# A change to a kernel

A Trainium2 kernel in raw Bass. Each change is traced through the code before it is run; then its result is given, and at the end why.

## The inputs

From the reference program:

~~~python
kernel_name = 'mk_seq_postln_d2_jaxref_r8_9a7290'
~~~

The reference program's inputs, by name, type and shape:

~~~text
L0_attn_hidden_states: float32 [8, 512, 128]
L0_attn_Wq: float32 [128, 1024]
L0_attn_Wk: float32 [128, 1024]
L0_attn_Wv: float32 [128, 1024]
L0_attn_Wo: float32 [1024, 128]
L0_attn_rel_bias_table: float32 [32, 16]
L0_ffn_gate_W: float32 [128, 8]
L0_ffn_gate_b: float32 [8]
L0_ffn_W1: float32 [8, 128, 256]
L0_ffn_b1: float32 [8, 256]
L0_ffn_W2: float32 [8, 256, 128]
L0_ffn_b2: float32 [8, 128]
L0_ffn_ln_gamma: float32 [128]
L0_ffn_ln_beta: float32 [128]
L1_attn_qkv_w: float32 [128, 384]
L1_attn_qkv_b: float32 [384]
L1_attn_qn_scale: float32 [8]
L1_attn_qn_bias: float32 [8]
L1_attn_kn_scale: float32 [8]
L1_attn_kn_bias: float32 [8]
L1_attn_ttt_gate: float32 [128, 512]
L1_attn_ttt_val: float32 [128, 512]
L1_attn_ttt_proj: float32 [512, 128]
L1_attn_proj_w: float32 [128, 128]
L1_attn_proj_b: float32 [128]
L1_ffn_norm_weight: float32 [128]
L1_ffn_router_weight: float32 [16, 128]
L1_ffn_router_bias: float32 [16]
L1_ffn_fc1_weight: float32 [16, 512, 128]
L1_ffn_fc1_bias: float32 [16, 512]
L1_ffn_fc2_weight: float32 [16, 128, 512]
L1_ffn_fc2_bias: float32 [16, 128]
~~~

## The kernel

This version passes the check below. Parts that the changes do not touch are left out, as marked.

~~~python
from contextlib import ExitStack
import math
import numpy as np
import concourse.bass as bass
from concourse import mybir
from concourse.alu_op_type import AluOpType as ALU
F32 = mybir.dt.float32
F32R = mybir.dt.float32r
BF16 = mybir.dt.bfloat16
I32 = mybir.dt.int32
U32 = mybir.dt.uint32
ACT = mybir.ActivationFunctionType
AX = mybir.AxisListType
P = 128
D = 128
BATCH, SEQ = 8, 512
N_TOK = BATCH * SEQ
TILES = N_TOK // P
# ... lines 19 to 32 left out
class Core:
# ... lines 34 to 37 left out
    def sem(self, name):
        self.n += 1
        self.semaphores.append(self.nc.alloc_semaphore(f"{name}_{self.n}"))
        return self.semaphores[-1]
# ... lines 42 to 45 left out
    def sb(self, stack, name, shape, dt=F32):
        self.n += 1
        return stack.enter_context(self.nc.sbuf_tensor(f"{name}_{self.n}", shape, dt))
# ... lines 49 to 51 left out
def prepare(core, ins, keep):
# ... lines 53 to 57 left out
    keep["x_in"] = x_in = core.sem("x_in")
    with ExitStack() as st:
# ... lines 60 to 64 left out
        names = ("b_in", "zeroed", "line_done", "line_copied", "line_out", "w_hi_ready")
        b_in, zeroed, line_done, line_copied, line_out, w_hi_ready = (core.sem(n) for n in names)
        w_in = [core.sem(f"w_in{i}") for i in range(3)]
# ... lines 68 to 79 left out
        def _(pool):
            pool.memset(ident[:, :], 0.0).then_inc(zeroed, 1)
            pool.wait_ge(zeroed, 1)
# ... lines 83 to 104 left out
def transpose_tokens(core, src, dst, ident):
    nc = core.nc
    with ExitStack() as st:
        bank = [core.ps(st, f"tt{i}", [P, 4, P]) for i in range(4)]
        turn_done, by_act, by_dve = core.sem("tt_done"), core.sem("tt_by_act"), core.sem("tt_by_dve")
# ... lines 110 to 128 left out
def transpose_parts(core, src, parts, ident):
    nc = core.nc
    hi, lo = parts
    with ExitStack() as st:
        bank = [core.ps(st, f"tp{i}", [P, 4, P]) for i in range(4)]
        turn_done, hi_ready, lo_ready = core.sem("tp_done"), core.sem("tp_hi"), core.sem("tp_lo")
# ... lines 135 to 155 left out
def attention(core, ins, keep):
# ... lines 157 to 161 left out
    PAIRS = HEADS // 2
    STEPS = PAIRS * BATCH
    GROUP = 4
    GW = GROUP * D_KV
    with ExitStack() as st:
# ... lines 167 to 184 left out
        (score_done, scored, exp_done, inv_ready, turn_done, turned_hi, turned_lo, ctx_done, ctx_ready,
         val_done, val_hi, val_lo, qk_done, qk_hi, qk_lo, staged, x_turned, x_hi, x_lo, sum_done, scaled_ready, added) = (core.sem(n) for n in names)
        block = st.enter_context(nc.Block())
        def steps_of(step):
            for s in range(STEPS + 2):
                step(s, s // PAIRS, s % PAIRS, s >= STEPS - PAIRS)
        bias_in, wo_in = [core.sem(f"bias_in{i}") for i in range(HEADS // 2)], core.sem("wo_in")
# ... lines 192 to 199 left out
        is_step = lambda s: 0 <= s < STEPS
        after = lambda s, n: s >= n
# ... lines 202 to 334 left out
        def _(act):
# ... lines 336 to 360 left out
            def exps(s, p, i, a):
                act.wait_ge(scored, 8 * s + 2 * i + a + 1)
                act.activation(prob[p][a][:, i, :], prob[p][a][:, i, :], ACT.Exp, bias=negmax[p][:, i, a:a + 1], scale=-1.0,
                               accum_out=total[p][:, i, a:a + 1]).then_inc(exp_done, 1)
# ... lines 365 to 402 left out
        def _(dve):
# ... lines 404 to 431 left out
            def scale_head(back, r, a):
# ... lines 433 to 436 left out
                dve.tensor_tensor(scaled[a][:, :, :], out_ps[:, :].rearrange("p (t d) -> p t d", t=QT),
                                  inv[r % 4][:, :, a:a + 1].to_broadcast([P, QT, D]), ALU.mult).then_inc(scaled_ready, 1)
# ... lines 439 to 480 left out
def layernorm(core, src, dst):
# ... lines 482 to 484 left out
    with ExitStack() as st:
# ... lines 486 to 488 left out
        summed, meaned, centred, last_centred, squared, var_ready, var_eps, std_ready, inv_ready, scaled = (core.sem("ln_" + n) for n in (
            "summed", "meaned", "centred", "last_centred", "squared", "var_ready", "var_eps", "std_ready", "inv_ready", "scaled"))
        block = st.enter_context(nc.Block())
        tiles = [slice(g * G, (g + 1) * G) for g in range(GROUPS)]
        wide = lambda v, g: v[:, tiles[g]].unsqueeze(2).to_broadcast([P, G, D])
        @block.vector
        def _(dve):
            for g in range(GROUPS):
                dve.tensor_reduce(tot[:, tiles[g]], src[:, tiles[g], :], AX.X, ALU.add).then_inc(summed, 1)
                dve.wait_ge(summed, g + 1)
# ... lines 499 to 546 left out
def gates_0(core, ins, keep):
    nc = core.nc
    xT, hot, top = keep["xT"], keep["hot"], keep["top"]
    with ExitStack() as st:
# ... lines 551 to 555 left out
        logits_done, did, exp_done, rank_ready = (core.sem(n) for n in ("logits_done", "did", "exp_done", "rank_ready"))
        block = st.enter_context(nc.Block())
        over = lambda v: v.unsqueeze(2).to_broadcast([P, TILES, E_0])
        along = lambda v: v[:, :].unsqueeze(1).to_broadcast([P, TILES, E_0])
# ... lines 560 to 576 left out
            def then(instruction):
                done[0] += 1
                instruction.then_inc(did, 1)
                dve.wait_ge(did, done[0])
# ... lines 581 to 601 left out
def places_0(core, keep):
# ... lines 603 to 605 left out
    with ExitStack() as st:
        ones, before = core.sb(st, "ones", [P, P]), core.sb(st, "before", [P, P])
# ... lines 608 to 619 left out
        ones_ready, const_ready, counted, did, tiled, weighed, turned_back = (core.sem(n) for n in (
            "ones_ready", "const_ready", "counted", "did", "tiled", "weighed", "turned_back"))
# ... lines 622 to 624 left out
        def _(pool):
# ... lines 626 to 637 left out
            for i in range(R):
                pool.wait_ge(tiled, i + 1)
                pool.tensor_tensor(what[i][:, :, 1, :], in_tile[i][:, :, :], top[:, i, :].unsqueeze(2).to_broadcast([P, TILES, S]),
                                   ALU.mult).then_inc(weighed, 1)
        @block.tensor
        def _(pe):
# ... lines 644 to 646 left out
            pe.matmul(total_ps[:, :, :, :].rearrange("p i t e -> p (i t e)"), ones[:, :],
                      hot[:, :, :, :].rearrange("p i t e -> p (i t e)"), start=True, stop=True).then_inc(counted, 1)
# ... lines 649 to 657 left out
        def _(dve):
            n = 0
            def then(instruction):
                nonlocal n
                n += 1
                instruction.then_inc(did, 1)
                dve.wait_ge(did, n)
            by_expert = lambda v: v[:, :, :, :].rearrange("p i t e -> p i e t")
            apart = lambda v: v[:, :, :].rearrange("p (i e) t -> p i e t", i=R)
            then(dve.memset(carry_t[:, :, 1:], 1.0))
            dve.wait_ge(counted, 1)
            then(dve.tensor_copy(apart(total), by_expert(total_ps)))
            dve.wait_ge(const_ready, CONSTS)
            then(dve.tensor_tensor_scan(flat(run[:, :, :]), flat(carry_t[:, :, :]), flat(total[:, :, :]), 0.0, ALU.mult, ALU.add))
            then(dve.tensor_scalar(groups_i[:, :, :], apart(run)[:, :, :, TILES - 1], float(PAIR * P - 1), None, ALU.add))
# ... lines 673 to 677 left out
            then(dve.scalar_tensor_tensor(slot[:, :, :], flat(base[:, :, :]).unsqueeze(2).to_broadcast([P, R * E_0, TILES]), float(PAIR * P),
                                          slot[:, :, :], ALU.mult, ALU.add))
            then(dve.tensor_tensor(apart(slot), apart(slot), by_expert(before_ps), ALU.add))
            then(dve.tensor_tensor(apart(slot), apart(slot), by_expert(hot), ALU.mult))
# ... lines 682 to 688 left out
            for i in range(R):
                then(dve.tensor_tensor(in_tile[i][:, :, :], high[:, i, :].unsqueeze(2).to_broadcast([P, TILES, S]),
                                       tile_no[:, :].unsqueeze(1).to_broadcast([P, TILES, S]), ALU.is_equal))
                dve.tensor_tensor(in_lane[i][:, :, :], low[:, i, :].unsqueeze(2).to_broadcast([P, TILES, P]),
                                  lane[:, :].unsqueeze(1).to_broadcast([P, TILES, P]), ALU.is_equal).then_inc(tiled, 1)
                if i:
                    dve.wait_ge(turned_back, 2 * i)
                dve.tensor_tensor(what[i][:, :, 0, :], in_tile[i][:, :, :], value[i].unsqueeze(2).to_broadcast([P, TILES, S]),
                                  ALU.mult).then_inc(turned_back, 1)
            for i in range(R):
                then(dve.tensor_tensor(owned[:, i, :, :], upto[:, i, :].unsqueeze(1).to_broadcast([P, K, E_0]),
                                       tile_no[:, 0:K].unsqueeze(2).to_broadcast([P, K, E_0]), ALU.is_le))
            then(dve.tensor_reduce(owner[:, :, :], owned[:, :, :, :], AX.X, ALU.add))
            then(dve.tensor_scalar(expert[:, :, :], owner[:, :, :], float(E_0 - 1), None, ALU.min))
# ... lines 703 to 707 left out
def experts_0(core, keep, i):
# ... lines 709 to 715 left out
    with ExitStack() as st:
# ... lines 717 to 724 left out
        (one_ready, ids_ready, x_turned, x_ready, rest_ready, h_done, hs_ready, h_turned, hT_ready, y_done, y_ready, row_ready) = (core.sem(n) for n in names)
        gathered, sent = [core.sem(f"gathered{j}") for j in range(RING)], [core.sem(f"sent{j}") for j in range(RING)]
# ... lines 727 to 822 left out
        def _(dve):
            if i == 0:
                dve.wait_ge(keep["w_in"], 96)
            def step(n, p):
                m, q = n - 1, (p - 1) % 2
                if live(m):
# ... lines 829 to 832 left out
                    dve.tensor_tensor(hs[q][:, :, :], h_ps[q][:, :].rearrange("p (g h) -> p g h", g=G),
                                      b1[:, bass.ds(e, 1), :].to_broadcast([P, G, H_0]), ALU.add).then_inc(hs_ready, 1)
                m, q, r = n - 3, (p - 1) % 2, (p - 3) % RING
                if live(m):
# ... lines 837 to 840 left out
                    dve.tensor_tensor(y[q][:, :, :], y_ps[q][:, 0:G * D].rearrange("p (g d) -> p g d", g=G),
                                      b2[:, bass.ds(e, 1), :].to_broadcast([P, G, D]), ALU.add).then_inc(y_ready, 1)
# ... lines 843 to 863 left out
def finish_0(core, keep, gamma, beta):
# ... lines 865 to 867 left out
    with ExitStack() as st:
# ... lines 869 to 872 left out
        did, finished = core.sem("fdid"), core.sem("finished")
        fetched = [core.sem(f"fetched{g}") for g in range(GROUPS)]
        centred, squared, var_ready, rooted, inv_ready = ([core.sem(f"{n}{i}") for i in range(2)] for n in (
# ... lines 876 to 878 left out
        by_token = lambda v, g: v[:, tiles[g]].unsqueeze(2).to_broadcast([P, G, D])
        along = lambda v, n: v[:, :].unsqueeze(1).to_broadcast([P, n, D])
# ... lines 881 to 888 left out
            def then(instruction):
                nonlocal n
                n += 1
                instruction.then_inc(did, 1)
                dve.wait_ge(did, n)
# ... lines 894 to 946 left out
def ffn_0(core, ins, keep):
# ... lines 948 to 952 left out
    with ExitStack() as st:
# ... lines 954 to 960 left out
        keep["w_in"], keep["x_out"] = w_in, x_out = core.sem("w_in"), core.sem("x_out")
        keep["gw"], keep["gb"], keep["g_in"] = gw, gb, g_in = core.sb(st, "gw", [P, E_0]), core.sb(st, "gb", [P, E_0]), core.sem("g_in")
# ... lines 963 to 989 left out
def qkv(core, ins, keep):
# ... lines 991 to 993 left out
    with ExitStack() as st:
# ... lines 995 to 1001 left out
        laid, mm_done, biased, squared, summed, rooted, did_a, did_b = (core.sem(n) for n in (
            "laid", "mm_done", "biased", "squared", "summed", "rooted", "did_a", "did_b"))
        eps_done, inv_ready, v_biased = (core.sem(n) for n in ("eps_done", "inv_ready", "v_biased"))
        v_done, v_copied = core.sem("v_done"), core.sem("v_copied")
        block = st.enter_context(nc.Block())
        group = lambda g: slice(g * G, (g + 1) * G)
        def finish(eng, g, did):
            heads = qk[:, group(g), :].rearrange("p t (h d) -> p (t h) d", d=HD)
            wide = lambda v: v[:, group(g), :].rearrange("p t h -> p (t h)").unsqueeze(2).to_broadcast([P, G * 2 * TTT_HEADS, HD])
            eng.wait_ge(inv_ready, g + 1)
            eng.tensor_tensor(heads, heads, wide(inv), ALU.mult).then_inc(did, 1)
            for k, (other, op) in enumerate(((scale, ALU.mult), (shift, ALU.add))):
                eng.wait_ge(did, 3 * (g // 2) + k + 1)
                eng.tensor_tensor(qk[:, group(g), :], qk[:, group(g), :], other[:, :].unsqueeze(1).to_broadcast([P, G, 2 * D]), op).then_inc(did, 1)
# ... lines 1016 to 1028 left out
        def _(dve):
            dve.wait_ge(p_in, 96)
            for g in range(GROUPS + 2):
# ... lines 1032 to 1042 left out
                if 0 <= k < GROUPS:
                    dve.wait_ge(squared, k + 1)
                    dve.tensor_reduce(norm[:, group(k), :], sq[k % 2][:, :, :].rearrange("p t (h d) -> p t h d", d=HD),
                                      AX.X, ALU.add).then_inc(summed, 1)
# ... lines 1047 to 1051 left out
        def _(act):
            for g in range(GROUPS + 1):
                if g < GROUPS:
                    act.wait_ge(biased, G * (g + 1))
                    if g >= 2:
                        act.wait_ge(summed, g - 1)
# ... lines 1058 to 1061 left out
                if g >= 1:
                    act.wait_ge(summed, g)
                    act.activation(norm[:, group(g - 1), :], norm[:, group(g - 1), :], ACT.Sqrt).then_inc(rooted, 1)
        @block.gpsimd
        def _(pool):
            pool.wait_ge(p_in, 96)
            for i, wide in enumerate((scale, shift, scale, shift)):
                half = wide[:, (i // 2) * D:(i // 2 + 1) * D].rearrange("p (h d) -> p h d", d=HD)
                pool.tensor_copy(half, small[:, i, :].unsqueeze(1).to_broadcast([P, TTT_HEADS, HD])).then_inc(laid, 1)
            pool.wait_ge(laid, 4)
            for g in range(GROUPS):
                pool.wait_ge(v_copied, g + 1)
                pool.tensor_tensor(v[:, group(g), :], v[:, group(g), :],
                                   b[:, 2 * D:].unsqueeze(1).to_broadcast([P, G, D]), ALU.add).then_inc(v_biased, 1)
# ... lines 1076 to 1079 left out
def ttt_grads(core, keep, grad_ps):
# ... lines 1081 to 1085 left out
    with ExitStack() as st:
        sb = lambda name, shape: [core.sb(st, f"{name}{i}", shape) for i in range(2)]
# ... lines 1088 to 1098 left out
        (kT_staged, k_staged, u_done, v_done, sg_ready, v_copied, s_ready, h_ready, c_ready, slope_ready, w_ready,
         h_turned, hT_ready, pred_done, dp_ready, dp_turned, dpT_ready, dh_done, du_ready, dv_ready,
         dwp_done, dwg_done, dwv_done, dpT_hi, w_hi, w_lo) = (core.sem(n) for n in names)
# ... lines 1102 to 1245 left out
def newton_schulz(core, keep, grad_ps):
# ... lines 1247 to 1251 left out
    assert NS_ITERS == 5
    with ExitStack() as st:
# ... lines 1254 to 1269 left out
        (copied, squared, totals, rooted, eps_done, inv_ready, turned, const_ready, updated,
         a_done, a_ready, t_ready, aa_done, b_ready, ba_done, ba_ready,
         a2_done, a2_ready, t2_ready, aa2_done, b2_ready, g_done, g_ready,
         x_done, xT_done, x_ready, xT_ready) = (core.sem(n) for n in names)
# ... lines 1274 to 1276 left out
        PAIRS = 2
        nth = lambda r, m: M * r + m + 1
        @block.scalar
        def _(act):
            for m in range(M):
                act.activation(first[m], x_ps[m], ACT.Copy, scale=grad_scale).then_inc(copied, 1)
            for m in range(M):
# ... lines 1284 to 1286 left out
                act.activation(sq[:, :], first[m], ACT.Square, accum_out=part[:, m:m + 1]).then_inc(squared, 1)
# ... lines 1288 to 1398 left out
def ttt_output(core, ins, keep):
    nc = core.nc
    x, qT, wpT = (keep[k] for k in ("x", "q_parts", "projT"))
    with ExitStack() as st:
# ... lines 1403 to 1405 left out
        w_hi, w_lo = core.sem("ow_hi"), core.sem("ow_lo")
# ... lines 1407 to 1412 left out
        p_in, fused, fuse_copied, biased, u_done, sg_ready, s_ready, h_ready, o_done, added = (core.sem(n) for n in (
# ... lines 1414 to 1420 left out
        def _(pool):
            pool.wait_ge(p_in, 32)
            pool.tensor_tensor(x[:, :, :], x[:, :, :], pb[:, :].unsqueeze(1).to_broadcast([P, TILES, D]), ALU.add).then_inc(biased, 1)
# ... lines 1424 to 1495 left out
def ttt_layer(core, ins, keep):
    nc = core.nc
    with ExitStack() as st:
# ... lines 1499 to 1502 left out
        w_in, ones_ready, proj_turned, proj_copied = (core.sem(n) for n in ("w_in", "ones_ready", "proj_turned", "proj_copied"))
        keep["qkv_w"], keep["qkv_b"] = core.sb(st, "qkv_w", [P, 3 * D]), core.sb(st, "qkv_b", [P, 3 * D])
        keep["small"] = core.sb(st, "small", [P, 4, HD])
        keep["p_in"] = p_in = core.sem("p_in")
# ... lines 1507 to 1546 left out
E_1, F_1 = 16, 512
FC = F_1 // P
# ... lines 1549 to 1553 left out
ACC_W = D + 4
def route_1(core, ins, keep):
    nc = core.nc
    x, xT, rows, by_expert, ident = (keep[k] for k in ("x", "xT", "rows", "by_expert", "ident"))
    with ExitStack() as st:
# ... lines 1559 to 1562 left out
        r_in, squared, summed, did, rooted, by_pool = (core.sem(n) for n in ("r_in", "squared", "summed", "did", "rooted", "by_pool"))
        with ExitStack() as ph:
# ... lines 1565 to 1571 left out
            def _(act):
                for g in range(4):
                    if g >= 2:
                        act.wait_ge(summed, g - 1)
# ... lines 1576 to 1578 left out
            def scale(eng, groups, did, n):
                for g in groups:
                    eng.tensor_tensor(xn[:, group(g), :], x[:, group(g), :], inv[:, group(g)].unsqueeze(2).to_broadcast([P, G, D]), ALU.mult).then_inc(did, 1)
                    n += 1
                    eng.wait_ge(did, n)
                    eng.tensor_tensor(xn[:, group(g), :], xn[:, group(g), :], nw[:, :].unsqueeze(1).to_broadcast([P, G, D]), ALU.mult).then_inc(did, 1)
# ... lines 1585 to 1587 left out
            @block.vector
            def _(dve):
                for g in range(4):
                    dve.wait_ge(squared, g + 1)
                    dve.tensor_reduce(ms[:, group(g)], sq[g % 2][:, :, :], AX.X, ALU.add).then_inc(summed, 1)
                dve.wait_ge(summed, 4)
                dve.tensor_scalar(ms[:, :], ms[:, :], 1.0 / D, LN_EPS, ALU.mult, ALU.add).then_inc(did, 1)
                dve.wait_ge(rooted, 1)
                dve.reciprocal(inv[:, :], ms[:, :]).then_inc(did, 1)
                dve.wait_ge(did, 2)
                dve.wait_ge(r_in, 16)
                scale(dve, range(0, 3), did, 2)
            @block.gpsimd
            def _(pool):
                pool.wait_ge(did, 2)
                pool.wait_ge(r_in, 16)
                scale(pool, range(3, 4), by_pool, 0)
        transpose_tokens(core, xn, xT, ident)
        rw, rwT = core.sb(st, "rw", [E_1, D]), core.sb(st, "rwT", [P, E_1])
        rb_col = core.sb(st, "rb_col", [E_1, 1])
        wide = core.sb(st, "wide", [E_1, CHUNKS, SEQ])
        m, r = core.sb(st, "m", [P, TILES]), core.sb(st, "r", [P, TILES])
        w = core.sb(st, "w", [P, TILES, E_1])
        turn_ps = core.ps(st, "turn_ps", [P, E_1])
        logit_ps = core.ps(st, "logit_ps", [P, TILES, E_1])
        wide_ps = [core.ps(st, f"wide_ps{i}", [E_1, SEQ]) for i in range(2)]
        w_in, turned, copied, logits_done, wide_done, wide_ready, spread, did2, exp_done = (core.sem(n) for n in (
            "w_in", "turned", "copied", "logits_done", "wide_done", "wide_ready", "spread", "did2", "exp_done"))
        block = st.enter_context(nc.Block())
        @block.sync
        def _(sp):
            sp.dma_start(rw[:, :], ins["L1_ffn_router_weight"]).then_inc(w_in, 16)
            sp.dma_start(rb_col[:, :], ins["L1_ffn_router_bias"].rearrange("(e a) -> e a", a=1)).then_inc(w_in, 16)
            for c in range(CHUNKS):
                sp.wait_ge(wide_ready, c + 1)
                sp.dma_start(by_expert[c * E_1:(c + 1) * E_1, :], wide[:, c, :]).then_inc(spread, 16)
            sp.wait_ge(spread, 16 * CHUNKS)
        @block.tensor
        def _(pe):
            pe.wait_ge(w_in, 32)
            pe.transpose(turn_ps[:, :], rw[:, :], ident[0:E_1, 0:E_1]).then_inc(turned, 1)
            pe.wait_ge(copied, 1)
            for c in range(CHUNKS + 1):
                if c < CHUNKS:
                    if c >= 2:
                        pe.wait_ge(wide_ready, c - 1)
                    pe.matmul(wide_ps[c % 2][:, :], rwT[:, :], xT[:, c * SEQ:(c + 1) * SEQ], start=True, stop=True).then_inc(wide_done, 1)
                if c >= 1:
                    pe.wait_ge(wide_ready, c)
                    for k in range(4):
                        mm = pe.transpose(logit_ps[:, 4 * (c - 1) + k, :], wide[:, c - 1, k * P:(k + 1) * P], ident[0:E_1, 0:E_1])
            mm.then_inc(logits_done, 1)
        @block.scalar
        def _(act):
            act.wait_ge(turned, 1)
            act.copy(rwT[:, :], turn_ps[:, :]).then_inc(copied, 1)
            for c in range(CHUNKS):
                act.wait_ge(wide_done, c + 1)
                act.activation(wide[:, c, :], wide_ps[c % 2][:, :], ACT.Identity, bias=rb_col[:, 0:1]).then_inc(wide_ready, 1)
            act.wait_ge(did2, 2)
            act.activation(w[:, :, :], w[:, :, :], ACT.Exp).then_inc(exp_done, 1)
        @block.vector
        def _(dve):
            done = [0]
            def then(instruction):
                done[0] += 1
                instruction.then_inc(did2, 1)
                dve.wait_ge(did2, done[0])
            over = lambda v: v[:, :].unsqueeze(2).to_broadcast([P, TILES, E_1])
            dve.wait_ge(logits_done, 1)
            then(dve.tensor_reduce(m[:, :], logit_ps[:, :, :], AX.X, ALU.max))
            then(dve.tensor_tensor(w[:, :, :], logit_ps[:, :, :], over(m), ALU.subtract))
            dve.wait_ge(exp_done, 1)
            then(dve.tensor_reduce(m[:, :], w[:, :, :], AX.X, ALU.add))
            then(dve.reciprocal(r[:, :], m[:, :]))
            then(dve.tensor_tensor(rows[:, :, D:ROW_W], w[:, :, :], over(r), ALU.mult))
def choose_1(core, ins, keep):
    nc = core.nc
    by_expert, slots, ident = keep["by_expert"], keep["slots"], keep["ident"]
    BITS = 31
# ... lines 1668 to 1683 stand in the diff
            block = ph.enter_context(nc.Block())
            @block.sync
            def _(sp):
                sp.dma_start(b1_rows[:, :], ins["L1_ffn_fc1_bias"].rearrange("e (c p) -> (e c) p", p=P)).then_inc(b1_in, 16)
                sp.dma_start(keep["rows_dram"].rearrange("(t p) w -> p t w", p=P), rows[:, :, :]).then_inc(rows_out, 16)
                for e in range(W_RING):
                    sp.dma_start(keep["ew1"][e][:, :, :], ins["L1_ffn_fc1_weight"][e, :, :].rearrange("(c p) d -> p c d", p=P)).then_inc(w_in[e], 16)
                    sp.dma_start(keep["ew2"][e][:, :], ins["L1_ffn_fc2_weight"][e, :, :]).then_inc(w_in[e], 16)
                sp.dma_start(b2_all[:, :], ins["L1_ffn_fc2_bias"].rearrange("e d -> (e d)").partition_broadcast(P)).then_inc(b2_in, 16)
            @block.scalar
            def _(act):
                act.wait_ge(b_turned, 1)
                act.copy(b1_all[:, :], b_ps[:, :]).then_inc(b_ready, 1)
# ... lines 1697 to 1705 stand in the diff
                def then(instruction):
                    nonlocal n
                    n += 1
                    instruction.then_inc(did, 1)
                    dve.wait_ge(did, n)
# ... lines 1711 to 1745 stand in the diff
        sel_total = core.sb(st, "sel_total", [P, 1])
        slot_i, hi_i, lo_i = i32("slot_i", [P, SEQ]), i32("hi_i", [P, SEQ]), i32("lo_i", [P, SEQ])
        hi, lo = core.sb(st, "hi", [P, SEQ]), core.sb(st, "lo", [P, SEQ])
        digits = core.sb(st, "digits", [P, 2, TILES, E_1])
        digit_ps = [core.ps(st, f"digit_ps{i}", [P, 4, P]) for i in range(2)]
        before_ready, sel_did, offs_done, turned, digits_ready = (core.sem(n) for n in ("before_ready", "sel_did", "offs_done", "turned", "digits_ready"))
        ones_ready = core.sem("ones_ready")
        with ExitStack() as ph:
            block = ph.enter_context(nc.Block())
            @block.gpsimd
            def _(pool):
                pool.affine_select(out=before[:, :], in_=same[:, :], compare_op=ALU.is_gt, fill=0.0, base=0,
                                   pattern=[[1, P]], channel_multiplier=-1).then_inc(before_ready, 1)
                pool.memset(ones[:, :], 1.0).then_inc(ones_ready, 1)
            @block.vector
            def _(dve):
                n = 0
                def then(instruction):
                    nonlocal n
                    n += 1
                    instruction.then_inc(sel_did, 1)
                    dve.wait_ge(sel_did, n)
                t = fixed[:, :].bitcast(F32)
                then(dve.tensor_scalar(above[:, :], by_expert[:, :], t, 0.0, ALU.is_gt, ALU.add, accum_out=totals[:, 0:1]))
                then(dve.tensor_scalar(level[:, :], by_expert[:, :], t, 0.0, ALU.is_equal, ALU.add, accum_out=totals[:, 1:2]))
                dve.wait_ge(ones_ready, 1)
                then(dve.tensor_tensor_scan(run[:, :], ones[:, :], level[:, :], 0.0, ALU.mult, ALU.add))
                dve.wait_ge(offs_done, 1)
                then(dve.tensor_scalar(room[:, 0:1], sum_ps[:, 1:2], -1.0, float(CAP), ALU.mult, ALU.add))
                then(dve.tensor_tensor(room[:, 1:2], room[:, 0:1], sum_ps[:, 2:3], ALU.subtract))
                then(dve.scalar_tensor_tensor(level[:, :], run[:, :], room[:, 1:2], level[:, :], ALU.is_le, ALU.mult))
                then(dve.tensor_tensor(above[:, :], above[:, :], level[:, :], ALU.add))
                then(dve.tensor_tensor_scan(run[:, :], ones[:, :], above[:, :], 0.0, ALU.mult, ALU.add))
                then(dve.tensor_copy(sel_total[:, :], run[:, SEQ - 1:SEQ]))
                dve.wait_ge(offs_done, 2)
                then(dve.tensor_copy(offset[:, :], sum_ps[:, 3:4]))
                then(dve.scalar_tensor_tensor(run[:, :], run[:, :], offset[:, :], above[:, :], ALU.add, ALU.mult))
                then(dve.tensor_scalar(slot_i[:, :], run[:, :], -1.0, None, ALU.add))
                then(dve.tensor_single_scalar(hi_i[:, :], slot_i[:, :], 4, ALU.arith_shift_right))
                then(dve.tensor_single_scalar(lo_i[:, :], slot_i[:, :], 15, ALU.bitwise_and))
                then(dve.tensor_copy(hi[:, :], hi_i[:, :]))
                then(dve.tensor_copy(lo[:, :], lo_i[:, :]))
                for i in range(2):
                    dve.wait_ge(turned, i + 1)
                    dve.tensor_copy(digits[:, i, :, :].rearrange("p (s c) e -> p c s e", c=4),
                                    digit_ps[i][:, :, :].rearrange("p c (s e) -> p c s e", e=E_1)).then_inc(digits_ready, 1)
            @block.tensor
            def _(pe):
                pe.wait_ge(before_ready, 1)
                pe.wait_ge(sel_did, 2)
                pe.matmul(sum_ps[:, 1:2], same[:, :], totals[:, 0:1], start=True, stop=True)
                pe.matmul(sum_ps[:, 2:3], before[:, :], totals[:, 1:2], start=True, stop=True).then_inc(offs_done, 1)
                pe.wait_ge(sel_did, 9)
                pe.matmul(sum_ps[:, 3:4], before[:, :], sel_total[:, :], start=True, stop=True).then_inc(offs_done, 1)
                for i, src in enumerate((hi, lo)):
                    pe.wait_ge(sel_did, 15 + i)
                    for c in range(4):
                        mm = pe.transpose(digit_ps[i][:, c, :], src[:, c * P:(c + 1) * P], ident[:, :])
                    mm.then_inc(turned, 1)
        G = 8
        H = [core.sb(st, f"H{i}", [P, G, E_1, 16]) for i in range(2)]
        L = [core.sb(st, f"L{i}", [P, G, E_1, 16]) for i in range(2)]
        nums, token = core.sb(st, "nums", [P, 16]), core.sb(st, "token", [P, TILES])
        diag, mod8, pair = core.sb(st, "diag", [P, 8]), core.sb(st, "mod8", [P, 8]), core.sb(st, "pair", [P, 16])
        p_i, p_hi = i32("p_i", [P, 16]), i32("p_hi", [P, 16])
        found = [core.sb(st, f"found{g}", [P, 8, 16]) for g in range(2)]
        index = [core.sb(st, f"index{g}", [P, 16]) for g in range(2)]
        spread = [core.sb(st, f"spread{g}", [P, 8, 16]) for g in range(2)]
        token_ps = [core.ps(st, f"token_ps{g}", [P, 8, 16]) for g in range(2)]
        slot_ps = core.ps(st, "slot_ps", [P, E_1 * HALVES])
        tables, h_ready, l_ready, weighed, part_done, slots_done, masks = (core.sem(n) for n in (
            "tables", "h_ready", "l_ready", "weighed", "part_done", "slots_done", "masks"))
        block = st.enter_context(nc.Block())
        ROUNDS = TILES // G
        nums_wide = nums[:, :].unsqueeze(1).to_broadcast([P, G * E_1, 16])
        @block.gpsimd
        def _(pool):
            pool.iota(nums[:, :], pattern=[[1, 16]], base=0, channel_multiplier=0, allow_small_or_imprecise_dtypes=True).then_inc(tables, 1)
            pool.iota(token[:, :], pattern=[[P, TILES]], base=0, channel_multiplier=1, allow_small_or_imprecise_dtypes=True).then_inc(tables, 1)
            pool.iota(p_i[:, :], pattern=[[0, 16]], base=0, channel_multiplier=1).then_inc(tables, 1)
# ... lines 1826 to 1835 left out
        def _(dve):
            dve.wait_ge(tables, 3)
            n = 0
            def then(instruction):
                nonlocal n
                n += 1
                instruction.then_inc(masks, 1)
                dve.wait_ge(masks, n)
            for r in range(ROUNDS):
                if r >= 2:
                    dve.wait_ge(part_done, r - 1)
                dig = digits[:, 1, r * G:(r + 1) * G, :].rearrange("p t e -> p (t e)").unsqueeze(2).to_broadcast([P, G * E_1, 16])
                dve.tensor_tensor(L[r % 2][:, :, :, :].rearrange("p t e n -> p (t e) n"), dig, nums_wide, ALU.is_equal).then_inc(l_ready, 1)
                dig = digits[:, 0, r * G:(r + 1) * G, :].rearrange("p t e -> p (t e)").unsqueeze(2).to_broadcast([P, G * E_1, 16])
# ... lines 1850 to 1857 left out
            for g in range(2):
                then(dve.tensor_tensor(found[g][:, :, :], token_ps[g][:, :, :], diag[:, :].unsqueeze(2).to_broadcast([P, 8, 16]), ALU.mult))
                then(dve.tensor_reduce(index[g][:, :], found[g][:, :, :].rearrange("p e l -> p l e"), AX.X, ALU.add))
                then(dve.tensor_tensor(spread[g][:, :, :], index[g][:, :].unsqueeze(1).to_broadcast([P, 8, 16]),
                                       mod8[:, :].unsqueeze(2).to_broadcast([P, 8, 16]), ALU.mult))
# ... lines 1863 to 1880 left out
def experts_1(core, ins, keep):
    nc = core.nc
    slots, ident, b1_all, b2_all = (keep[k] for k in ("slots", "ident", "b1_all", "b2_all"))
    rows_dram, acc_dram = keep["rows_dram"], keep["acc_dram"]
    w1, w2, w_in = keep["ew1"], keep["ew2"], keep["w_in"]
    with ExitStack() as st:
        ring = lambda name, shape, k: [core.sb(st, f"{name}{i}", shape) for i in range(k)]
        w1T, w2T = ring("w1T", [P, FC, P], 2), ring("w2T", [P, FC, D], 3)
        xe, gate = ring("xe", [P, HALVES, ROW_W], RING), ring("gate", [P, HALVES], RING)
        xeT, hT, y = ring("xeT", [P, CAP], 2), ring("ehT", [P, FC, CAP], 2), ring("ey", [P, HALVES, ACC_W], RING)
        w_ps = [core.ps(st, f"w_ps{i}", [P, FC, P]) for i in range(2)]
# ... lines 1892 to 1896 left out
        (pads, w_turned, w1_ready, w2_ready, gate_ready, x_turned, x_ready, h_done, h_ready,
         y_done, y_biased, y_ready, g_ready, scattered) = (core.sem(n) for n in names)
        gathered = [core.sem(f"gathered{i}") for i in range(RING)]
# ... lines 1900 to 1910 left out
        def _(pool):
# ... lines 1912 to 1920 left out
            def scatter(m):
                if m == 0:
                    pool.wait_ge(keep["acc_cleared"], 16)
# ... lines 1924 to 1928 left out
                for a in range(HALVES):
                    k = HALVES * m + a
                    pool.indirect_dma_start(out=acc_dram, out_offset=bass.IndirectOffsetOnAxis(ap=slots[:, k:k + 1], axis=0),
# ... lines 1932 to 1935 left out
            for i in range(RING):
                pool.memset(y[i][:, :, D + 1:ACC_W], 0.0).then_inc(pads, 1)
# ... lines 1938 to 1943 left out
        def _(pe):
            def turn_weights(n):
# ... lines 1946 to 1949 left out
                for c in range(FC):
# ... lines 1951 to 1954 left out
                for c in range(FC):
# ... lines 1956 to 1964 left out
            def first_layer(n):
                pe.wait_ge(x_ready, n + 1)
                pe.wait_ge(w1_ready, n + 1)
                for c in range(FC):
# ... lines 1969 to 1973 left out
            def second_layer(m):
# ... lines 1975 to 1978 left out
                for a in range(HALVES):
                    for c in range(FC):
                        mm = pe.matmul(y_ps[m % 2][:, a, :], hT[m % 2][:, c, a * P:(a + 1) * P], w2T[m % 3][:, c, :], start=(c == 0), stop=(c == FC - 1))
# ... lines 1982 to 1993 left out
        def _(act):
# ... lines 1995 to 2001 left out
            for n in range(E_1):
# ... lines 2003 to 2006 left out
                for c in range(FC):
                    act.wait_ge(h_done, 2 * n + c // 2 + 1)
                    g = act.activation(hT[n % 2][:, c, :], h_ps[c // 2][:, c % 2, :], ACT.Gelu, bias=b1_all[:, FC * n + c:FC * n + c + 1])
# ... lines 2010 to 2012 left out
        def _(dve):
# ... lines 2014 to 2025 left out
            def finish(m):
# ... lines 2027 to 2030 left out
                dve.tensor_copy(y[r][:, :, D:D + 1], gate[r][:, :].unsqueeze(2)).then_inc(g_ready, 1)
                dve.wait_ge(y_done, m + 1)
                dve.tensor_tensor(y[r][:, :, 0:D], y_ps[m % 2][:, :, :], b2_all[:, m * D:(m + 1) * D].unsqueeze(1).to_broadcast([P, HALVES, D]),
                                  ALU.add).then_inc(y_biased, 1)
                dve.wait_ge(y_biased, m + 1)
                dve.tensor_tensor(y[r][:, :, 0:D], y[r][:, :, 0:D], gate[r][:, :].unsqueeze(2).to_broadcast([P, HALVES, D]), ALU.mult).then_inc(y_ready, 1)
# ... lines 2037 to 2045 left out
def combine_1(core, keep):
    nc = core.nc
    x, acc_dram = keep["x"], keep["acc_dram"]
    with ExitStack() as st:
        acc = core.sb(st, "acc", [P, TILES, ACC_W])
        idle, inv = core.sb(st, "idle", [P, TILES]), core.sb(st, "cinv", [P, TILES])
        acc_in, did = core.sem("acc_in"), core.sem("cdid")
        block = st.enter_context(nc.Block())
        @block.sync
        def _(sp):
            sp.dma_start(acc[:, :, :], acc_dram.rearrange("(t p) w -> p t w", p=P)).then_inc(acc_in, 16)
        @block.vector
        def _(dve):
# ... lines 2059 to 2066 left out
            dve.tensor_tensor(acc[:, :, 0:D], acc[:, :, 0:D], inv[:, :].unsqueeze(2).to_broadcast([P, TILES, D]), ALU.mult).then_inc(did, 1)
# ... lines 2068 to 2070 left out
def ffn_1(core, ins, keep):
    nc = core.nc
    keep["rows_dram"] = nc.dram_tensor("rows_dram", [N_TOK, ROW_W], F32, kind="Internal").ap()
    keep["acc_dram"] = nc.dram_tensor("acc_dram", [N_TOK, ACC_W], F32, kind="Internal").ap()
    with ExitStack() as st:
        keep["rows"] = core.sb(st, "rows", [P, TILES, ROW_W])
        keep["slots"] = core.sb(st, "slots", [P, E_1 * HALVES], U32)
        keep["b1_all"], keep["b2_all"] = core.sb(st, "b1_all", [P, E_1 * FC]), core.sb(st, "b2_all", [P, E_1 * D])
        keep["ew1"], keep["ew2"] = ([core.sb(st, f"{n}{i}", shape) for i in range(W_RING)] for n, shape in (("ew1", [P, FC, D]), ("ew2", [P, F_1])))
        with ExitStack() as ph:
            keep["by_expert"] = core.sb(ph, "by_expert", [P, SEQ])
            route_1(core, ins, keep)
            core.end_of_phase()
            for name in ("rows_out", "acc_cleared", "b2_in", "b_ready"):
                keep[name] = core.sem(name)
            keep["w_in"] = [core.sem(f"w_in{i}") for i in range(W_RING)]
# ... lines 2087 to 2090 left out
def store_out(core, src, out):
    nc = core.nc
    with ExitStack() as st:
        out_sent = core.sem("out_sent")
# ... lines 2095 to 2099 left out
def build(nc, ins, out, stop="all"):
    core = Core(nc)
    with ExitStack() as st:
        keep = {
            "x": core.sb(st, "x", [P, TILES, D]),
            "ident": core.sb(st, "ident", [P, P]),
            "bias_line": nc.dram_tensor("bias_line", [HEADS, 2 * SEQ], F32, kind="Internal").ap(),
# ... lines 2107 to 2138 left out
~~~

## The check

Each version is built for the chip and then run in the instruction-level simulator with its race detector on. The run must end, and the outputs must be finite and agree with the reference within bounds. A version can fail by a data race, a semaphore race, a deadlock, NaN or inf, wrong values, a read of memory that it has not written, or a refusal by the build. The simulator fills memory that was never written with NaN and refuses most reads of bytes that still belong to an earlier tile.

## Change 1, to the kernel above

~~~diff
--- before.py
+++ after.py
@@ -1668,16 +1668,16 @@
     with ExitStack() as st:
         i32 = lambda name, shape: core.sb(st, name, shape, I32)
         diff, same, before = i32("diff", [P, P]), core.sb(st, "same", [P, P]), core.sb(st, "before", [P, P])
+        same_r = core.sb(st, "same_r", [P, P], F32R)
         junk = core.sb(st, "junk", [P, SEQ])
-        count = core.sb(st, "count", [P, 1])
-        fixed, trial, flip, bit_i = (i32(n, [P, 1]) for n in ("fixed", "trial", "flip", "bit_i"))
-        bit_f, sign = core.sb(st, "bit_f", [P, 1]), core.sb(st, "sign", [P, 1])
+        count = core.sb(st, "count", [P, 2], F32R)
+        fixed, trial, flip, other = (i32(n, [P, 1]) for n in ("fixed", "trial", "flip", "other"))
+        sign = core.sb(st, "sign", [P, 1])
         sum_ps = core.ps(st, "sum_ps", [P, 4])
-        consts, summed, did = (core.sem(n) for n in ("consts", "summed", "did"))
-        FIRST, START, STEPS = 3, 8, 6
+        consts, same_ready, counted, summed, did = (core.sem(n) for n in ("consts", "same_ready", "counted", "summed", "did"))
         rows, b1_all, b2_all = (keep[k] for k in ("rows", "b1_all", "b2_all"))
         rows_out, acc_cleared, b2_in, w_in, b_ready = (keep[k] for k in ("rows_out", "acc_cleared", "b2_in", "w_in", "b_ready"))
-        zero, b1_rows = core.sb(st, "zero", [P, TILES, ACC_W]), core.sb(st, "b1_rows", [E_1 * FC, P])
+        zero, b1_rows = core.sb(st, "zero", [P, ACC_W]), core.sb(st, "b1_rows", [E_1 * FC, P])
         zeroed, b1_in, b_turned = (core.sem(n) for n in ("zeroed", "b1_in", "b_turned"))
         with ExitStack() as ph:
             b_ps = core.ps(ph, "b_ps", [P, E_1 * FC])
@@ -1697,9 +1697,10 @@
             @block.gpsimd
             def _(pool):
                 pool.iota(diff[:, :], pattern=[[-1, P]], base=P, channel_multiplier=1).then_inc(consts, 1)
-                pool.memset(zero[:, :, :], 0.0).then_inc(zeroed, 1)
+                pool.memset(zero[:, :], 0.0).then_inc(zeroed, 1)
                 pool.wait_ge(zeroed, 1)
-                pool.dma_start(keep["acc_dram"].rearrange("(t p) w -> p t w", p=P), zero[:, :, :]).then_inc(acc_cleared, 16)
+                pool.dma_start(keep["acc_dram"].rearrange("(t p) w -> p t w", p=P),
+                               zero[:, :].unsqueeze(1).to_broadcast([P, TILES, ACC_W])).then_inc(acc_cleared, 16)
             @block.vector
             def _(dve):
                 n = 0
@@ -1711,35 +1712,34 @@
                 dve.wait_ge(consts, 1)
                 then(dve.tensor_single_scalar(diff[:, :], diff[:, :], E_1 - 1, ALU.bitwise_and))
                 then(dve.tensor_scalar(same[:, :], diff[:, :], 0.0, None, ALU.is_equal))
-                then(dve.tensor_scalar(junk[:, :], by_expert[:, :], 0.0, 0.0, ALU.is_ge, ALU.add, accum_out=count[:, :]))
-                assert n == FIRST
+                dve.tensor_copy(same_r[:, :], same[:, :]).then_inc(same_ready, 1)
+                def count_from(threshold):
+                    dve.tensor_scalar(junk[:, :], by_expert[:, :], threshold, 0.0, ALU.is_ge, ALU.add, accum_out=count[:, 0:1]).then_inc(counted, 1)
+                dve.wait_ge(same_ready, 1)
+                count_from(0.0)
                 dve.wait_ge(summed, 1)
                 then(dve.tensor_scalar(sign[:, :], sum_ps[:, 0:1], float(CAP), -1.0, ALU.is_lt, ALU.mult))
                 then(dve.tensor_copy(fixed[:, :], sign[:, :]))
-                then(dve.memset(bit_f[:, :], float(1 << (BITS - 1))))
-                then(dve.tensor_copy(bit_i[:, :], bit_f[:, :]))
-                then(dve.tensor_tensor(trial[:, :], fixed[:, :], bit_i[:, :], ALU.bitwise_xor))
-                assert n == START
+                then(dve.tensor_single_scalar(trial[:, :], fixed[:, :], 1 << (BITS - 1), ALU.bitwise_xor))
                 for bit in range(BITS - 1, -1, -1):
-                    then(dve.tensor_scalar(junk[:, :], by_expert[:, :], trial[:, :].bitcast(F32), 0.0, ALU.is_ge, ALU.add, accum_out=count[:, :]))
+                    count_from(trial[:, :].bitcast(F32))
+                    if bit < BITS - 1:
+                        then(dve.tensor_tensor(fixed[:, :], fixed[:, :], flip[:, :], ALU.bitwise_xor))
                     if bit:
-                        then(dve.memset(bit_f[:, :], float(1 << (bit - 1))))
-                        then(dve.tensor_copy(bit_i[:, :], bit_f[:, :]))
+                        then(dve.tensor_single_scalar(other[:, :], fixed[:, :], 1 << (bit - 1), ALU.bitwise_xor))
                     dve.wait_ge(summed, BITS - bit + 1)
                     then(dve.tensor_scalar(flip[:, :], sum_ps[:, 0:1], float(CAP), float(1 << bit), ALU.is_ge, ALU.mult))
-                    then(dve.tensor_tensor(fixed[:, :], fixed[:, :], flip[:, :], ALU.bitwise_xor))
                     if bit:
-                        then(dve.tensor_tensor(trial[:, :], fixed[:, :], bit_i[:, :], ALU.bitwise_xor))
+                        then(dve.tensor_tensor(trial[:, :], other[:, :], flip[:, :], ALU.bitwise_xor))
+                then(dve.tensor_tensor(fixed[:, :], fixed[:, :], flip[:, :], ALU.bitwise_xor))
             @block.tensor
             def _(pe):
-                pe.wait_ge(did, FIRST)
-                pe.matmul(sum_ps[:, 0:1], same[:, :], count[:, :], start=True, stop=True).then_inc(summed, 1)
-                for r in range(BITS):
+                for r in range(BITS + 1):
                     if r == BITS // 2:
                         pe.wait_ge(b1_in, 16)
                         pe.transpose(b_ps[:, :], b1_rows[:, :], ident[0:E_1 * FC, 0:E_1 * FC]).then_inc(b_turned, 1)
-                    pe.wait_ge(did, START + STEPS * r + 1)
-                    pe.matmul(sum_ps[:, 0:1], same[:, :], count[:, :], start=True, stop=True).then_inc(summed, 1)
+                    pe.wait_ge(counted, r + 1)
+                    pe.matmul(sum_ps[:, 0:2], same_r[:, :], count[:, :], start=True, stop=True).then_inc(summed, 1)
         above, level, run = (core.sb(st, n, [P, SEQ]) for n in ("above", "level", "run"))
         ones = core.sb(st, "ones_row", [P, SEQ])
         totals, room, offset = core.sb(st, "totals", [P, 2]), core.sb(st, "room", [P, 2]), core.sb(st, "offset", [P, 1])
~~~

### Trace

1. Hunks in order.
   - Setup: adds `same_r` [P,P] F32R. `count` becomes [P,2] F32R. `bit_f` and `bit_i` go and `other` comes. `same_ready` and `counted` are new semaphores. `zero` shrinks to [P,ACC_W].
   - Pool: the memset covers [P,ACC_W], and the clearing DMA reads it through a broadcast over TILES.
   - Vector: `same_r` copy, `count_from` into `count[:, 0:1]`, and reordered bit steps using `other` and immediate XORs.
   - Tensor: one loop of BITS+1 = 32 matmuls, waiting on `counted`, writing `sum_ps[:, 0:2]` from `same_r` and all of `count`.

2. Clearing DMA. The memset increments `zeroed`, and `pool.wait_ge(zeroed, 1)` precedes the DMA. Source and destination both have shape [128, 32, ACC_W], both F32. The Trainium skill's DMA page says that a source may repeat, while a destination must name each element once. The destination view of `acc_dram` still names each element once. Its last dim is ACC_W = 132 contiguous elements, 528 bytes, giving 4096 runs over 16 engines, about 256 each, far below the descriptor limit. This closes. `zero` also falls from 32*528 = 16896 to 528 bytes, so space shrinks overall.

3. Semaphore counts. `count_from(0.0)` gives `counted` = 1. The PE at r=0 waits for 1 and raises `summed` to 1, which the vector engine awaits. At bit 30, `counted` is 2, the PE at r=1 raises `summed` to 2, and the wait is 31-30+1 = 2. At bit 15, `counted` is 17 and the wait is 17. At bit 0, `counted` is 32, the PE at r=31 gives `summed` = 32, and the wait is 32. At r=15 the PE also waits for `b1_in` 16, which the sync DMA supplies without depending on this loop. There is no cycle.

4. Could `same_r` be read by the PE before it lands? `dve.wait_ge(same_ready, 1)` stands before the first `count_from`, and the PE's first read follows `counted` 1. `same` itself was finished by `then` before the copy. That closes it.

5. Could `count` or `junk` be overwritten while in use? `count_from` at bit 29 follows the wait for `summed` 2, so matmul r=1 has read `count`, and that matmul needed `counted` 2, so the earlier write to `junk` and `count` is complete. In the other direction, `flip` reads `sum_ps[:, 0:1]` inside `then`, which waits on `did`. The next `count_from`, and hence the next matmul, comes after it. Ordered both ways.

6. Bit logic. At bit 30 there is no old flip, `other` = fixed ^ 2^29, `flip` = decision * 2^30, and `trial` = other ^ flip, which is the new fixed with bit 29 toggled. At bit 29, `fixed` absorbs the old flip before `flip` is rewritten, and `other` takes 2^28. At bit 0, `fixed` absorbs the flip of bit 1, no `other` is made, `flip` gets bit 0, and the line after the loop absorbs it. `other` and `trial` are each written before being read. `trial` is rewritten only after `summed` shows that the count reading it finished. Values match the old scheme.

7. Operands. The XOR immediates reach 2^30. The vector-operand page of the Trainium skill says an immediate in bit mode is a raw 32-bit pattern, and the code already uses integer immediates with `bitwise_and`. Counts up to 512 and a 0/1 `same_r` need few mantissa bits. The Trainium skill does not say what rounding float32r applies, nor that an accumulator output in F32R is refused.

8. Who writes each byte of `count`? It has two columns. The only writer is `accum_out=count[:, 0:1]`, called 32 times. The complete pool, scalar, sync and vector blocks of this phase are on the page: iota, the `zero` memset, the clearing DMA, the DMA that stores `rows`, DMAs of biases and weights, the b1 copy, and the vector chain. None names `count[:, 1:2]`. Yet `pe.matmul(sum_ps[:, 0:2], same_r[:, :], count[:, :], ...)` streams both columns. At r=0, column 1 of all 128 partitions is read with no write under that name; at r=31 it is still so.

9. Does the junk reach a result? Output column n depends on moving column n only, so only `sum_ps[:, 1:2]` is spoiled. The vector engine reads only column 0 during the search. Later `pe.matmul(sum_ps[:, 1:2], same[:, :], totals[:, 0:1], start=True, stop=True)` overwrites column 1 before `room` reads it. Final values would therefore survive. The fault is the read itself: the check counts a read of memory not written, and bytes left by an earlier phase's tensor at that address also fall under it. If the address held finite leftovers and the simulator let them pass, nothing else would show.

10. Old dependencies. The PE's waits on `did` vanish with `FIRST` and `START`, and `counted` replaces each. `b_ps` and its transpose keep their position at r=15. The later phase uses the F32 `same`, which is unchanged. Nothing further appears.

11. Forecast. Ordering, semaphore arithmetic and bit logic close. The unwritten second column of `count` is read by the first matmul on every schedule, so a refused read is the likeliest first failure. The remaining doubt is that its result is discarded and that stale bytes may be tolerated.

Verdict before the run: it reads memory that it has not written, or goes out of bounds (chance of passing: 36 in 100).

### Result

The version read memory that it had not written, or went out of bounds.

~~~text
RuntimeError: Attempt to read data for sbuf tensor count_801 (id: 405) accessed memory that's potentially conflicting with
  - rsq1_750 (line 48, 
~~~

## Trying a fix

Step 8 found this fault: `count_801` is `count`, whose column 1 nobody writes, and `rsq1_750` is the earlier tensor on its bytes. The message is cut after `line 48`. A repair must write column 1 before matmul r=0, keeping the two-column F32R form.

~~~diff
--- before.py
+++ after.py
@@ -1714,7 +1714,8 @@
                 then(dve.tensor_scalar(same[:, :], diff[:, :], 0.0, None, ALU.is_equal))
                 dve.tensor_copy(same_r[:, :], same[:, :]).then_inc(same_ready, 1)
+                dve.tensor_copy(count[:, 1:2], same[:, 0:1]).then_inc(same_ready, 1)
                 def count_from(threshold):
                     dve.tensor_scalar(junk[:, :], by_expert[:, :], threshold, 0.0, ALU.is_ge, ALU.add, accum_out=count[:, 0:1]).then_inc(counted, 1)
-                dve.wait_ge(same_ready, 1)
+                dve.wait_ge(same_ready, 2)
                 count_from(0.0)
                 dve.wait_ge(summed, 1)
~~~

Column 1 now gets finite 0 or 1 values from finished `same`, through the F32 to F32R copy form already used for `same_r`. `same_ready` reaches 2 before `count_from(0.0)`, so matmul r=0, behind `counted` 1, sees both writes. No space is added and `did` is unchanged. The remaining risk is a later fault that the refused read hid, such as F32R values or the XOR immediates; it weighs little. Chance of passing: 86 in 100.

The patched version passed the check.

The run confirms that writing column 1 ends the refused read and that the F32R operands and XOR immediates pass; it was not run on a chip. The patch cures the fault and keeps the two-column matmul. The first count now waits for the extra copy too. `pe.wait_ge(same_ready, 2)` before the tensor loop, with the vector wait removed, should also guard the matmul (not run).

## Why change 1 failed

The check's own rule decides: most reads of bytes that still belong to an earlier tensor are refused, whether or not the value is used, and this one was. Before the change, `count` was `[P, 1]` and `accum_out=count[:, :]` wrote all of it before each matmul.

On a chip this fault looks harmless (not run). By the Trainium skill's matmul page the result is `lhsT.T @ rhs`, so column 1 of `count` reaches only column 1 of `sum_ps`. The search reads column 0 alone, and the later `start=True` matmul from `totals[:, 0:1]` rewrites column 1 before `room` uses it.

The trace in hindsight. The forecast was right, and step 8 decided it. The result settles the doubt in steps 9 and 11: an earlier tensor's leftovers are not tolerated even though the product is discarded.

Step 10 holds for the loop index: the transpose still stands at r=15. Its place among the matmuls moves by one. Formerly one matmul stood before the loop, so 1 + 15 = 16 matmuls preceded the transpose; now r counts that first matmul and 15 precede it. Nothing depends on the shift.

The float32r questions that step 7 left open did not stop the patched version, which keeps the F32R `count` and `same_r`.

To carry over. When an operand is widened, check that every added element that is read has been written under that tensor's name, and that the write is complete before the first read, even if the result computed from it is never used.
